# A change to a kernel

A Trainium2 kernel in Tile. Each change is traced through the code before it is run; then its result is given, and at the end why.

## The inputs

The reference program's inputs, by name, type and shape:

~~~text
L0_attn_hidden_states: float32 [2, 1024, 512]
L0_attn_Wq: float32 [512, 1024]
L0_attn_Wk: float32 [512, 1024]
L0_attn_Wv: float32 [512, 2048]
L0_attn_Wg: float32 [512, 2048]
L0_attn_Ws: float32 [512, 1024]
L0_attn_Wo: float32 [2048, 512]
L0_attn_g_norm_weight: float32 [128]
L0_ffn_w_router: float32 [2, 512]
L0_ffn_w_fc: float32 [2, 2048, 512]
L0_ffn_w_proj: float32 [2, 512, 2048]
~~~

## The kernel

This version passes the check below. Parts that the changes do not touch are left out, as marked.

~~~python
from contextlib import ExitStack
import concourse.bass as bass
import concourse.tile as tile
from concourse.ap import dram_disjoint_views
from concourse import mybir
from concourse.bass import ts
from concourse.masks import make_identity
from concourse._compat import with_exitstack
F32 = mybir.dt.float32
AF = mybir.ActivationFunctionType
ALU = mybir.AluOpType
AX = mybir.AxisListType
P = 128
B, T, D = 2, 1024, 512
NT = B * T // P
NBLK = B * T // 512
DC = D // P
# ... lines 18 to 20 left out
H, DK, DV, M = 16, 64, 128, 64
HG = 4
NG = H // HG
NPR = HG // 2
NC = T // P
# ... lines 26 to 28 left out
ROW = D + 4
NOTOK = 1 << 20
# ... lines 31 to 51 left out
):
    nc = tc.nc
    PSUM = bass.MemoryType.PSUM
    const = ctx.enter_context(tc.tile_pool(name="const", bufs=1))
    large = ctx.enter_context(tc.tile_pool(name="large", bufs=11))
    sums = ctx.enter_context(tc.tile_pool(name="sums", bufs=6))
    wpool = ctx.enter_context(tc.tile_pool(name="wq", bufs=1))
    work = ctx.enter_context(tc.tile_pool(name="work", bufs=2))
    small = ctx.enter_context(tc.tile_pool(name="small", bufs=3))
    ps2 = ctx.enter_context(tc.tile_pool(name="ps2", bufs=2, space=PSUM))
    ps1 = ctx.enter_context(tc.tile_pool(name="ps1", bufs=1, space=PSUM))
    def token_rows(ph):
        return [large_tile([P, 4, ROW], f"x{ph}_{blk}") for blk in range(NBLK)]
    def large_tile(shape, name):
        return large.tile(shape, F32, tag="big", name=name)
    def sum_tile(shape, name):
        return sums.tile(shape, F32, tag="sum", name=name)
    rows = token_rows(0)
    wrow = wpool.tile([P, P, DC, NE], F32, tag="wq", name="wrow")
# ... lines 71 to 83 left out
    causal = const.tile([P, NPR, P], F32, tag="causal", name="causal")
# ... lines 85 to 94 left out
    eps = const.tile([P, 1], F32, tag="eps", name="eps")
    nc.gpsimd.memset(eps, EPS)
    warm = const.tile([P, 1], F32, tag="warm", name="warm")
    nc.scalar.activation(warm, eps, AF.Sqrt)
    strict = const.tile([P, P], F32, tag="strict", name="strict")
    nc.gpsimd.tensor_tensor(strict, causal[:, 0, :], ident, ALU.subtract)
    wd = const.tile([P, DC, P], F32, tag="wd", name="wd")
    nc.vector.tensor_tensor(
        wd, wrow[:, :, :, 0].rearrange("p q c -> p c q"),
        wrow[:, :, :, 1].rearrange("p q c -> p c q"), ALU.subtract,
    )
    wd = wd.rearrange("p c q -> p (c q)")
    toki = const.tile([P, NT], mybir.dt.int32, tag="toki", name="toki")
    nc.gpsimd.iota(toki, pattern=[[P, NT]], base=0, channel_multiplier=1)
    tokid = const.tile([P, NT], F32, tag="tokid", name="tokid")
    nc.gpsimd.tensor_copy(tokid, toki)
    tili = const.tile([P, NT], mybir.dt.int32, tag="tili", name="tili")
    nc.gpsimd.iota(tili, pattern=[[P, NT]], base=0, channel_multiplier=0)
    tile0 = const.tile([P, NT], F32, tag="tile0", name="tile0")
    nc.gpsimd.tensor_copy(tile0, tili)
    def number_tokens(rows, blk, to):
        nc.gpsimd.tensor_copy(
            rows[blk][:, :, ROW - 1 : ROW].bitcast(mybir.dt.int32),
            toki[:, ts(to, 4)].unsqueeze(2),
# ... lines 119 to 127 stand in the diff
    nc.vector.tensor_scalar(gnh, gn, 0.5, None, ALU.mult)
    sk_st = const.tile([P, NPR, 2 * M], F32, tag="sk", name="sk")
    sv_st = const.tile([P, NPR, 2 * DV], F32, tag="sv", name="sv")
    nc.gpsimd.memset(sk_st, 0.0)
    nc.gpsimd.memset(sv_st, 0.0)
    sloti = work.tile([P, 2 * P], mybir.dt.int32, tag="e", name="sloti")
    nc.gpsimd.iota(sloti, pattern=[[1, 2 * P]], base=0, channel_multiplier=0)
    slot = work.tile([P, 2 * P], F32, tag="uT", name="slot")
    nc.gpsimd.tensor_copy(slot, sloti)
    xs = tc.dram_tile([NE * REGION, ROW], F32, name="xs")
    xs_views = dram_disjoint_views(xs, NT + NE)
# ... lines 139 to 144 stand in the diff
        return t
    def layernorm_T(src, xT, b, ph):
        for blk in range(2 * b, 2 * b + 2):
            xT[blk] = large_tile([P, DC, 512], f"xnT{ph}_{blk}")
            for j in range(4):
                nm = f"{ph}_{blk}_{j}"
                x = work.tile([P, D], F32, tag="xr", name=f"xr{nm}")
                nc.sync.dma_start(out=x, in_=src[ts(x1_block(blk) * 4 + j, P), :])
                st = small.tile([P, 6], F32, tag="bnst", name=f"bnst{nm}")
                nc.vector.bn_stats(st, x)
                mv = small.tile([P, 2], F32, tag="mv", name=f"mv{nm}")
# ... lines 156 to 159 left out
                nc.vector.tensor_scalar(x, x, mv[:, 0:1], rstd, ALU.subtract, ALU.mult)
                tp = ps1.tile([P, DC, P], F32, tag="tr", name=f"ln{nm}")
                for dc in range(DC):
                    nc.tensor.transpose(tp[:, dc, :], x[:, ts(dc, P)], ident)
                nc.scalar.copy(xT[blk][:, :, ts(j, P)], tp)
                yield
    A_TAGS = ("kET", "v", "sg", "msk")
    OP_TAGS = ((ps2, "at"), (ps2, "at"), (ps1, "ok"), (ps1, "ov"))
    def small_t(shape, tag, name, dt=F32, bufs=2):
        return small.tile(shape, dt, tag=tag, name=name, bufs=bufs)
    def load_expert(src, e, ck, name):
        t = large_tile([P, src.shape[2]], name)
        nc.sync.dma_start(
            out=t, in_=src[bass.ds(e * NHQ + ck, 1), :, :].rearrange("o p f -> p (o f)")
        )
        return t
    class Mixture:
        def __init__(self, ph, plan, split):
            self.ph, self.rows, self.split = ph, None, split
# ... lines 179 to 206 left out
        def rank(self, n):
# ... lines 208 to 223 left out
            V.tensor_tensor(r0, tokid[:, g], rp[:, 0:n], ALU.subtract)
            V.scalar_tensor_tensor(r1, rp[:, 0:n], float(REGION), r0, ALU.add, ALU.subtract)
            V.tensor_tensor(r1, r1, e1[:, g], ALU.mult)
            V.tensor_tensor(self.pos[:, g], r0, r1, ALU.add)
            rstd = rows[:, :, D + 1 : D + 2]
# ... lines 229 to 238 left out
        def count(self, name, *ns):
            total = ps1.tile([P, len(ns)], F32, tag="tr", name=f"{name}p{self.ph}")
            for i, n in enumerate(ns):
# ... lines 242 to 246 left out
        def lead_pass(self):
            V, ph, own = nc.vector, self.ph, self.own
            half = self.passes[0] * P
            total = self.count("nl", self.ranked)
            tab = small_t([P, 2], "ltab", f"ltab{ph}", mybir.dt.int32)
            self.base = small_t([P, 1], "base", f"base{ph}")
            V.tensor_scalar(tab[:, 0:1], total, float(half), None, ALU.is_ge)
            V.tensor_scalar(self.base, total, float(half), float(REGION), ALU.is_ge, ALU.mult)
            V.tensor_copy(tab[:, 1:2], self.base)
            V.tensor_scalar(own[:, 0:1], total, float(half), None, ALU.is_lt)
# ... lines 257 to 265 stand in the diff
            V.scalar_tensor_tensor(rel, self.r0, self.base, self.r1, ALU.subtract, ALU.add)
            one = work.tile([P, n, s], F32, tag="qT", name="one")
            for i in range(n):
                last = V.tensor_scalar(one[:, i, :], slot, rel[:, i : i + 1], None, ALU.is_equal)
            xT = large_tile([P, DC, s], "xsT_0")
            for half in range(2):
                pp = ps2.tile([P, 2, s], F32, tag="at", name=f"pick{half}")
                for dc in range(2):
                    for i in range(n):
                        nc.tensor.matmul(
                            pp[:, dc, :], lhsT=self.xn[i][:, ts(2 * half + dc, P)],
                            rhs=one[:, i, :], start=(i == 0), stop=(i == n - 1),
                        )
                nc.scalar.copy(xT[:, 2 * half : 2 * half + 2, :], pp)
            return xT, last
        def normalize(self):
            self.xn = []
            for i in range(self.ranked):
                row = self.rows[0][:, i, :]
                xn = work.tile([P, D], F32, tag=("og", "th")[i // 2], name=f"xn0_{i}")
                nc.vector.tensor_scalar(
                    xn, row[:, 0:D], row[:, D : D + 1], row[:, D + 1 : D + 2],
                    ALU.subtract, ALU.mult,
                )
                self.xn.append(xn)
        def load_tokens(self, ps):
            n = self.passes[ps]
            raw = large_tile([P, n, ROW], f"xs{self.ph}_{ps}")
            nc.sync.dma_start(
                out=raw,
                in_=xs[bass.ds(self.first[ps], n * P), :].rearrange("(j p) f -> p j f", p=P),
            )
            return raw
        def rest(self):
# ... lines 300 to 309 left out
            V.tensor_reduce(k, lt, AX.X, ALU.add)
            fixed = [0]
            if self.split:
                j = NPASS - 1
                fixed.append(j)
                V.tensor_tensor(own[:, j : j + 1], n1, n0, ALU.subtract)
# ... lines 316 to 318 left out
            for j in fixed:
                V.scalar_tensor_tensor(
                    k, own[:, j : j + 1], -float(self.passes[j]), k, ALU.mult, ALU.add
                )
            free = sorted(set(range(NPASS)) - set(fixed), key=lambda j: (-self.passes[j], j))
            for j in free:
                cap = float(self.passes[j])
                V.tensor_scalar(own[:, j : j + 1], k, cap, None, ALU.is_ge)
                if j != free[-1]:
                    V.scalar_tensor_tensor(k, own[:, j : j + 1], -cap, k, ALU.mult, ALU.add)
# ... lines 329 to 331 left out
            V.tensor_scalar(f0, own[:, 0:1], float(self.passes[0] * P), None, ALU.mult)
            for j in range(1, NPASS):
                start = float(self.starts[j] * P + REGION)
                V.tensor_scalar(f1, f0, -1.0, start, ALU.mult, ALU.add)
                V.scalar_tensor_tensor(f[:, j : j + 1], f0, 2.0, own[:, j : j + 1], ALU.mult, ALU.mult)
                V.scalar_tensor_tensor(
                    f[:, j : j + 1], own[:, j : j + 1], -start, f[:, j : j + 1], ALU.mult, ALU.add
                )
                V.tensor_tensor(f[:, j : j + 1], f[:, j : j + 1], f1, ALU.add)
                if j < NPASS - 1:
                    V.scalar_tensor_tensor(
                        f0, own[:, j : j + 1], float(self.passes[j] * P), f0, ALU.mult, ALU.add
# ... lines 344 to 349 stand in the diff
                for t in range(1 + e):
                    nc.sync.dma_start(
                        out=xs_views[NT + e][bass.ds(end + t * P, P), :], in_=blank
                    )
            for j in range(1, NPASS):
                self.first.append(ld(
                    tab[0:1, 2 + NPASS + j : 3 + NPASS + j],
                    min_val=0, max_val=NE * REGION - self.passes[j] * P,
                ))
                self.ex.append(ld(tab[0:1, 2 + j : 3 + j], min_val=0, max_val=1))
    def ffn(m, views):
        ph, PASSES = m.ph, m.passes
        first, ex, weight, ready = m.first, m.ex, {}, {}
        def weigh_tokens(ps, raw):
# ... lines 364 to 366 left out
            nc.vector.tensor_tensor(
                d.unsqueeze(2), raw[:, :, D + 1 : D + 2], raw[:, :, D + 2 : D + 3], ALU.mult
            )
            nc.vector.scalar_tensor_tensor(mw, d, -1.0, d, ALU.mult, ALU.min)
            nc.scalar.activation(mw, mw, AF.Exp)
            nc.vector.tensor_scalar(mw, mw, 2.0, 2.0, ALU.mult, ALU.add)
            nc.vector.reciprocal(mw, mw)
            weight[ps] = mw
        def prepare(ps, raw):
            n = PASSES[ps]
            xT = ready[ps] = large_tile([P, DC, n * P], f"xsT{ph}_{ps}")
            for j in range(n):
                xn = work.tile([P, D], F32, tag="og", name=f"xn{ph}_{ps}_{j}")
                nc.vector.tensor_scalar(
                    xn, raw[:, j, 0:D], raw[:, j, D : D + 1], raw[:, j, D + 1 : D + 2],
                    ALU.subtract, ALU.mult,
                )
                tp = ps1.tile([P, DC, P], F32, tag="tr", name=f"lt{ph}_{ps}_{j}")
# ... lines 385 to 390 left out
        def activate(h, hc, nm, psum=False):
# ... lines 392 to 394 left out
                r = work.tile([P, n], F32, tag="th", name=f"r{nm}")
# ... lines 396 to 406 left out
                hp = ps2.tile([P, n], F32, tag="pj", name=f"hp{nm}")
# ... lines 408 to 416 left out
        def token_sums(ps, xT):
            lo, hi = slice(0, 256), slice(256, 512)
            T = sum_tile([P, 3, 2, 256], f"T{ph}_{ps}")
            b12 = xT[:, 0:2, hi]
            V = nc.vector
            V.tensor_tensor(T[:, 0], b12, xT[:, 0:2, lo], ALU.subtract)
            yield
            V.tensor_tensor(T[:, 1], xT[:, 2:4, hi], T[:, 0], ALU.subtract)
            yield
            V.tensor_tensor(b12, xT[:, 2:4, hi], b12, ALU.subtract)
            yield
            V.tensor_tensor(T[:, 2], xT[:, 2:4, lo], T[:, 1], ALU.subtract)
            ready[ps, "T"] = T[:, 0], T[:, 1], b12, T[:, 2]
        def weight_sums(ps, ck, wfc):
            w = wfc.rearrange("p (k d h) -> p k d h", k=2, d=2)
            lo, hi = slice(0, 256), slice(256, 512)
            S = sum_tile([P, 3, 2, 256], f"S{ph}_{ps}_{ck}")
            a21 = w[:, 0, :, hi]
            G = nc.gpsimd
            G.tensor_tensor(S[:, 0], a21, w[:, 1, :, hi], ALU.add)
            G.tensor_tensor(S[:, 1], S[:, 0], w[:, 0, :, lo], ALU.subtract)
            G.tensor_tensor(a21, w[:, 0, :, lo], a21, ALU.subtract)
            G.tensor_tensor(S[:, 2], w[:, 1, :, lo], S[:, 1], ALU.subtract)
            return S[:, 0], S[:, 1], a21, S[:, 2]
        def output_sums(ps, ck, wp):
            w = wp.rearrange("p (k q d) -> p k q d", k=2, q=2)
            lo, hi = slice(0, 256), slice(256, 512)
            R = sum_tile([P, 3, 2, 256], f"R{ph}_{ps}_{ck}")
            b12 = w[:, 0, :, hi]
            G = nc.gpsimd
# ... lines 447 to 451 left out
        def unit_sums(ps, ck, q, a):
            nm = f"Q{ph}_{ps}_{ck}_{q}"
            if ck % 2 == 0:
                S = work.tile([P, 4, 256], F32, tag="qT", name=nm)
                S = [S[:, i, :] for i in range(4)]
            else:
                S = []
# ... lines 459 to 468 left out
        def hidden_fast(ps, ck, xT, T, wfc, S, a, sums):
# ... lines 470 to 472 left out
            for q in range(2):
                nm = f"{ph}_{ps}_{ck}_{q}"
                first, second = ts(q, P), slice(256 + q * P, 256 + (q + 1) * P)
                U = ps2.tile([P, 256], F32, tag="pj", name=f"hU{nm}")
                V = ps2.tile([P, 256], F32, tag="pj", name=f"hV{nm}")
                C = ps1.tile([P, 256], F32, tag="st", name=f"hC{nm}")
                def product(bank, left, right, start):
                    for d in range(2):
                        m.mark = nc.tensor.matmul(
                            bank, lhsT=left[:, d, :], rhs=right[:, d, :],
                            start=start and d == 0, stop=d == 1, skip_group_check=True,
                        )
                def keep(name):
                    t = work.tile([P, 256], F32, tag=name, name=f"{name}{nm}")
                    nc.scalar.copy(t, U)
                    return t
                hA = work.tile([P, 512], F32, tag="oT", name=f"hA{nm}")
                hB = work.tile([P, 512], F32, tag="oT", name=f"hB{nm}")
                product(U, w[:, 0, :, first], xT[:, 0:2, lo], True)
                p1 = keep("rC")
# ... lines 493 to 497 left out
                u2 = keep("e")
                yield
                product(U, S[2][:, :, first], T[2], False)
                u3 = keep("uT")
# ... lines 502 to 511 left out
        def send(ps, j, raw):
            tok = raw[:, j, ROW - 1 : ROW].bitcast(mybir.dt.int32)
            to, most = views[m.starts[ps] + j], NT * P - 1
            if m.split and ps == NPASS - 1:
                to, most = to[0:T, :], T - 1
# ... lines 517 to 524 left out
        def project_fast(ps, ck, a, S, wp, R, p, raw):
# ... lines 526 to 533 left out
            def product(bank, left, right, first, last):
                for t in range(2):
                    for q in range(2):
                        nc.tensor.matmul(
                            bank[:, t, :], lhsT=left(q)[:, ts(t, P)], rhs=right(q),
                            start=first and q == 0 and (t == 0 or last),
                            stop=last and q == 1, skip_group_check=True,
                        )
                        yield
            def keep(i, left, right):
                yield from product(p[i], left, right, ck == 0, ck == NHQ - 1)
            def add(i, left, right):
                bank = ps2.tile([P, 2, 256], F32, tag="at", name=f"oa{i}_{nm}")
# ... lines 547 to 558 left out
        def finish_fast(ps, p, raw):
            V, acc = nc.vector, p["sum"]
            u3 = work.tile([P, 2, 256], F32, tag="th", name=f"ou3{ph}_{ps}")
# ... lines 562 to 568 left out
            yield
            V.tensor_tensor(acc[:, 3], u3, acc[:, 3], ALU.add)
            for j in range(4):
                yield
                y = raw[:, j, 0:D].rearrange("p (c d) -> p c d", c=2)
                i = 2 * (j // 2)
                V.scalar_tensor_tensor(
                    y, acc[:, i : i + 2, j % 2, :], weight[ps][:, j : j + 1], y,
                    ALU.mult, ALU.add,
                )
                send(ps, j, raw)
        def project(ps, ck, a, wp, ops, raw):
            for j in range(PASSES[ps]):
                if ck == 0:
                    pool, tag = OP_TAGS[j]
                    ops.append(pool.tile([P, D], F32, tag=tag, name=f"op{ph}_{ps}_{j}"))
                for hc in range(HQ // P):
                    nc.tensor.matmul(
                        ops[j], lhsT=a[hc][:, ts(j, P)], rhs=wp[:, ts(hc, D)],
                        start=(ck == 0 and hc == 0), stop=(ck == NHQ - 1 and hc == HQ // P - 1),
                    )
                    yield
                if ck == NHQ - 1:
                    y = raw[:, j, 0:D]
                    nc.vector.scalar_tensor_tensor(
                        y, ops[j], weight[ps][:, j : j + 1], y, ALU.mult, ALU.add
                    )
                    send(ps, j, raw)
        def run(steps, n):
            for _ in range(n if steps else 0):
                next(steps, None)
        pending = ending = None
        for ps in range(NPASS):
            fast = PASSES[ps] == 4
# ... lines 603 to 615 stand in the diff
                if ck == (0 if ps else 2) and ps + 1 < NPASS:
                    raw_next = m.load_tokens(ps + 1)
                a, products, prep = [], [], None
                if fast:
                    S, R = weight_sums(ps, ck, wfc), output_sums(ps, ck, wp)
                    steps = hidden_fast(ps, ck, ready[ps], ready[ps, "T"], wfc, S, a, products)
                else:
                    steps = hidden(ps, ck, ready[ps], wfc, a)
                if ck == NHQ - 1 and ps + 1 < NPASS:
                    weigh_tokens(ps + 1, raw_next)
                    prep = prepare(ps + 1, raw_next)
                yield ps, ck
                early = ps == 0 and m.split
                for i, _ in enumerate(steps):
# ... lines 630 to 632 left out
                    if early and ck == 1:
                        with tc.issue_after(m.mark.ins), tc.issue_after(m.mark_dve.ins):
                            for _ in range((1, 2, 0, 0)[i]):
                                m.rank_next()
                    yield ps, ck
                if ps == 0 and ck == 0 and m.split:
                    with tc.issue_after(last.ins), tc.issue_after(m.mark.ins):
                        for _ in range(m.groups[1]):
                            m.feed()
                    with tc.issue_after(m.mark.ins), tc.issue_after(m.mark_dve.ins):
                        while m.seen < NT:
                            m.measure()
                if ps == 0 and ck == 1:
                    with tc.issue_after(m.mark.ins), tc.issue_after(m.mark_dve.ins):
                        weigh_tokens(0, raw)
                        m.rest()
                with tc.issue_after(m.mark.ins):
                    for _ in prep or ():
                        pass
                for _ in pending or ():
                    pass
                for _ in ending or ():
                    pass
                ending = None
                if ck == 0 and ps and PASSES[ps - 1] == 4:
                    ending = finish_fast(ps - 1, *before)
                    next(ending)
                if fast:
                    pending = project_fast(ps, ck, a, products, wp, R, ops, raw)
                else:
                    pending = project(ps, ck, a, wp, ops, raw)
            before = ops, raw
            if ps + 1 < NPASS:
                raw = raw_next
        for _ in pending:
            pass
        if fast:
            for _ in finish_fast(ps, ops, raw):
                pass
    class Unit:
        pass
# ... lines 674 to 680 stand in the diff
            self.rows[blk] = large_tile([P, 4, ROW], f"x{self.ph}_{blk}")
            for j in range(4):
                nc.sync.dma_start(
# ... lines 684 to 787 stand in the diff
                u.qT = prev.qT
                return
            u.qT = work.tile([P, NPR, 512], F32, tag="qT", name=f"qT{u.nm}")
            for pr in range(NPR):
                pj = ps2.tile([P, 512], F32, tag="pj", name=f"pq{u.nm}_{pr}")
# ... lines 793 to 799 stand in the diff
        def transpose_keys_slots(u):
            tp = ps1.tile([P, 2 * NPR, P], F32, tag="tr", name=f"tk{u.nm}")
            for pr in range(NPR):
                nc.tensor.transpose(tp[:, pr, :], u.k[:, ts(pr, P)], ident)
                nc.tensor.transpose(tp[:, NPR + pr, :], u.E[:, ts(pr, P)], ident)
            u.kET = work.tile([P, 2 * NPR, P], F32, tag="kET", name=f"kET{u.nm}", bufs=3)
            nc.scalar.copy(u.kET, tp)
        def masked_products(u, name, lT, rT):
            m = work.tile([P, HG, P], F32, tag="msk", name=f"{name}{u.nm}", bufs=3)
            for j in range(2):
                r = slice(j * 64, (j + 1) * 64)
                pp = ps2.tile([P, NPR, P], F32, tag="at", name=f"{name}p{u.nm}_{j}")
# ... lines 812 to 816 left out
                nc.vector.tensor_tensor(m[:, ts(j, NPR), :], pp, causal[:, 0:NPR, :], ALU.mult)
            return m
        def scores(u):
            u.A = masked_products(
                u, "A", u.kET[:, 0:NPR, :], u.qT[:, :, ts(u.c % 4, P)]
            )
        def running_sum(u, prev):
            u.CT = work.tile([P, NPR, P], F32, tag="CT", name=f"CT{u.nm}")
            for pr in range(NPR):
                nc.vector.tensor_tensor_scan(
                    u.CT[:, pr, :], ones, u.kET[:, NPR + pr, :],
                    prev.CT[:, pr, P - 1 : P] if u.c else 0.0, ALU.mult, ALU.add,
                )
            u.rC = work.tile([P, NPR, P], F32, tag="rC", name=f"rC{u.nm}")
            nc.vector.reciprocal(u.rC, u.CT)
        def slot_scores(u):
            op = ps2.tile([P, NPR, P], F32, tag="at", name=f"ok{u.nm}")
# ... lines 834 to 878 left out
            tp = ps1.tile([P, NPR, P], F32, tag="tr", name=f"tu{u.nm}")
# ... lines 880 to 887 left out
        def outputs(u):
# ... lines 889 to 905 left out
            nc.vector.tensor_tensor(ms, ms, u.rs, ALU.mult)
            nc.vector.tensor_tensor(ms, ms, u.rs, ALU.mult)
            nc.scalar.activation(ms, ms, AF.Sqrt, bias=eps, scale=1.0 / DV)
            nc.vector.reciprocal(ms, ms)
            nc.vector.tensor_tensor(ms, ms, u.rs, ALU.mult)
            sg = u.sg.rearrange("p (h v) -> p h v", h=HG)
            u.gated = nc.gpsimd.tensor_tensor(sg, sg, ms.to_broadcast([P, HG, DV]), ALU.mult)
            u.og = work.tile([P, HG, DV], F32, tag="og", name=f"og{u.nm}")
            nc.vector.tensor_tensor(u.og, op, sg, ALU.mult)
        def update_value_state(u):
            if u.c == NC - 1:
                return
            sp = ps1.tile([P, NPR, DV], F32, tag="st", name=f"svp{u.nm}")
            for h in range(HG):
                j = h % 2
                nc.tensor.matmul(
                    sp[j * M : (j + 1) * M, h // 2, :],
                    lhsT=u.E[:, ts(h, M)], rhs=u.v[:, ts(h, DV)], start=True, stop=True,
                )
            for j in range(2):
                r, v = slice(j * M, (j + 1) * M), ts(j, DV)
# ... lines 927 to 929 left out
                else:
                    nc.vector.tensor_tensor(st, sp[r, :, :], st, ALU.add)
        def transpose_out(u):
            tp = ps1.tile([P, HG, P], F32, tag="tr", name=f"to{u.nm}")
            for h in range(HG):
                nc.tensor.transpose(tp[:, h, :], u.og[:, h, :], ident)
            u.oT = work.tile([P, HG, P], F32, tag="oT", name=f"oT{u.nm}")
            nc.scalar.activation(u.oT, tp, AF.Copy, scale=gnh)
        def project_out(u):
            tag = "at" if u.i >= NT - 2 and u.g == NG - 1 else "pj"
# ... lines 940 to 946 stand in the diff
            nc.vector.tensor_tensor(x, pj, x, ALU.add)
            if u.g == NG - 1:
                then.feed()
        units = []
        for b in range(B):
            for g in range(NG):
                for c in range(NC):
                    u = Unit()
                    u.g, u.b, u.c = g, b, c
                    u.i = b * NC + c
                    u.blk = u.i // 4
                    u.nm = f"_{g}_{u.i}"
                    u.n = len(units)
# ... lines 960 to 975 stand in the diff
            old = units[i - 2] if i >= 2 else None
            def step():
                if not cur:
                    next(then_steps)
# ... lines 980 to 987 stand in the diff
            if old:
# ... lines 989 to 994 stand in the diff
            if old:
                project_out(old)
            step()
            if mid:
                update_key_state(mid)
                slot_weights(mid)
            if cur:
# ... lines 1002 to 1021 stand in the diff
                running_sum(cur, mid)
                queries(cur, mid)
                scores(cur)
                if cur.g == NG - 1 and cur.b == 0:
# ... lines 1026 to 1031 stand in the diff
                    elif cur.c == 3:
                        next(then_steps)
    first_mixture = Mixture(0, FIRST, True)
    last_mixture = Mixture(2, LAST, False)
    att = Attention(1)
    first_mixture.rows = rows
    for i in range(FIRST[1][0]):
# ... lines 1039 to 1051 stand in the diff
    attention(att, last_mixture, last_steps)
    for _ in last_steps:
        pass
def kernel(**inputs):
    import numpy as np
    import concourse.bacc as bacc
    from concourse.bass_utils import run_bass_kernel_spmd
    a = {k.removeprefix("L0_"): np.asarray(v) for k, v in inputs.items()}
    def columns(w, per):
        return w.reshape(DC, P, -1, per).transpose(2, 1, 0, 3)
    fc = a["ffn_w_fc"].reshape(NE, NHQ, HQ, DC, P).transpose(0, 1, 4, 3, 2)
    proj = a["ffn_w_proj"].reshape(NE, D, NHQ, HQ // P, P).transpose(0, 2, 4, 3, 1)
    ks = np.concatenate(
        [columns(a["attn_Wk"], HG * DK), columns(a["attn_Ws"], HG * M)], axis=3
    )
    laid = {
        "x": a["attn_hidden_states"].reshape(NT, P, D),
        "w_fc": fc.reshape(NE * NHQ, P, DC * HQ),
        "w_proj": proj.reshape(NE * NHQ, P, HQ // P * D),
        "w_router": a["ffn_w_router"].reshape(NE, DC, P).transpose(2, 1, 0).reshape(P, DC * NE),
        "w_q": columns(a["attn_Wq"], HG * DK).reshape(NG, P, -1),
        "w_ks": ks.reshape(NG, P, -1),
        "w_v": columns(a["attn_Wv"], HG * DV).reshape(NG, P, -1),
        "w_g": columns(a["attn_Wg"], HG * DV).reshape(NG, P, -1),
        "w_o": a["attn_Wo"].reshape(NG, HG, DV, D).transpose(0, 2, 1, 3).reshape(NG, P, -1),
# ... lines 1077 to 1080 left out
    for name, v in laid.items():
        v = np.ascontiguousarray(v)
        arrays[f"in_{name}_dram"] = v
        args.append(
            nc.dram_tensor(f"in_{name}_dram", v.shape, mybir.dt.from_np(v.dtype), kind="ExternalInput").ap()
        )
    args.append(nc.dram_tensor("out_0_dram", (NT, P, D), F32, kind="ExternalOutput").ap())
# ... lines 1088 to 1091 left out
~~~

## The check

Each version is built for the chip and then run in the instruction-level simulator with its race detector on. The run must end, and the outputs must be finite and agree with the reference within bounds. A version can fail by a data race, a semaphore race, a deadlock, NaN or inf, wrong values, a read of memory that it has not written, or a refusal by the build. The simulator fills memory that was never written with NaN and refuses most reads of bytes that still belong to an earlier tile. Tile gives a tile its slot at its first write; tiles of one tag take their slots in the order in which the code first writes them, while other ready work may be reordered; a deadlock over slots is found when the kernel is built.

## Change 1, to the kernel above

~~~diff
--- before.py
+++ after.py
@@ -119,9 +119,6 @@
         )
     for blk in range(NBLK):
         number_tokens(rows, blk, x1_block(blk))
-    blank = const.tile([P, ROW], F32, tag="blank", name="blank")
-    nc.gpsimd.memset(blank[:, 0 : ROW - 1], 0.0)
-    nc.gpsimd.memset(blank[:, ROW - 1 : ROW].bitcast(mybir.dt.int32), NOTOK)
     gn = const.tile([P, 1], F32, tag="gn", name="gn")
     nc.sync.dma_start(out=gn, in_=g_norm)
     gnh = const.tile([P, 1], F32, tag="gnh", name="gnh")
@@ -139,6 +136,8 @@
     x1 = tc.dram_tile([NT * P, D], F32, name="x1")
     x1_views = dram_disjoint_views(x1, NSLOT // P)
     out_views = dram_disjoint_views(out.rearrange("n p d -> (n p) d"), NSLOT // P)
+    vg_sums = [tc.dram_tile([P, 2 * 4 * 512], F32, name=f"vgs{g}") for g in range(NG)]
+    ks_sums = [tc.dram_tile([P, 2 * 4 * 256], F32, name=f"kss{g}") for g in range(NG)]
     def load_w(src, name):
         t = large_tile([P, src.shape[1]], name)
         nc.sync.dma_start(out=t, in_=src)
@@ -257,9 +256,16 @@
             ld = nc.sync.value_load
             self.ex = [ld(tab[0:1, 0:1], min_val=0, max_val=1)]
             self.first = [ld(tab[0:1, 1:2], min_val=0, max_val=REGION)]
-            self.wfc0 = load_expert(w_fc, self.ex[0], 0, f"wfc{ph}_0_0")
-            self.wp0 = load_expert(w_proj, self.ex[0], 0, f"wp{ph}_0_0")
-            self.raw0 = self.load_tokens(0)
+            load = lambda: load_expert(w_fc, self.ex[0], 0, f"wfc{ph}_0_0")
+            if self.split:
+                self.wfc0 = load()
+                self.load_outer()
+                self.raw0 = self.load_tokens(0)
+            else:
+                self.raw0 = self.load_tokens(0)
+                self.wfc0 = load()
+        def load_outer(self):
+            self.wp0 = load_expert(w_proj, self.ex[0], 0, f"wp{self.ph}_0_0")
         def pick(self):
             V, n, s = nc.vector, self.ranked, self.passes[0] * P
             rel = small_t([P, n], "rel", "rel")
@@ -344,6 +350,9 @@
                     )
             V.tensor_scalar(tab[:, 2 : 2 + NPASS], own, -1.0, 1.0, ALU.mult, ALU.add)
             V.tensor_copy(tab[:, 3 + NPASS :], f[:, 1:])
+            blank = sum_tile([P, ROW], f"blank{ph}")
+            nc.gpsimd.memset(blank[:, 0 : ROW - 1], 0.0)
+            nc.gpsimd.memset(blank[:, ROW - 1 : ROW].bitcast(mybir.dt.int32), NOTOK)
             ld = nc.sync.value_load
             for e in range(NE):
                 end = ld(tab[0:1, e : e + 1], min_val=e * REGION, max_val=e * REGION + NT * P)
@@ -603,13 +612,15 @@
             ops = {} if fast else []
             for ck in range(NHQ):
                 if ps == 0 and ck == 0:
-                    wfc, wp, raw = m.wfc0, m.wp0, m.raw0
+                    wfc, raw = m.wfc0, m.raw0
                     if m.split:
                         m.normalize()
                         ready[0], last = m.pick()
                     else:
                         for _ in prepare(0, raw):
                             pass
+                        m.load_outer()
+                    wp = m.wp0
                 else:
                     wfc = load_expert(w_fc, ex[ps], ck, f"wfc{ph}_{ps}_{ck}")
                     wp = load_expert(w_proj, ex[ps], ck, f"wp{ph}_{ps}_{ck}")
@@ -674,7 +685,7 @@
     class Attention:
         def __init__(self, ph):
             self.ph, self.rows, self.xT = ph, [None] * NBLK, [None] * NBLK
-            self.weights, self.vg, self.sums = {}, {}, {}
+            self.vg, self.ks, self.q, self.o = {}, {}, {}, {}
         def norm(self, b):
             return layernorm_T(x1, self.xT, b, self.ph)
         def load_rows(self, blk):
@@ -684,104 +695,169 @@
                     out=self.rows[blk][:, j, 0:D], in_=x1[ts(x1_block(blk) * 4 + j, P), :]
                 )
             number_tokens(self.rows, blk, blk)
-        def group_weights(self, b, g):
-            if (b, g) not in self.weights:
-                wq = wpool.tile([P, DC * HG * DK], F32, tag="wq", name=f"wq{b}_{g}")
-                wks = load_w(w_ks[g], f"wks{b}_{g}")
-                nc.sync.dma_start(out=wq, in_=w_q[g])
-                wv, wg = self.value_gate_weights(b, g)
-                self.weights[b, g] = wks, wq, wv, wg, load_w(w_o[g], f"wo{b}_{g}")
-            return self.weights[b, g]
-        def value_gate_weights(self, b, g):
-            if (b, g) not in self.vg:
-                self.vg[b, g] = load_w(w_v[g], f"wv{b}_{g}"), load_w(w_g[g], f"wg{b}_{g}")
-            return self.vg[b, g]
-        def group_sums(self, b, g):
-            wv, wg = (
-                w.rearrange("p (k d n) -> p k d n", k=2, d=2) for w in self.value_gate_weights(b, g)
-            )
-            T = [sum_tile([P, 3, 512], f"G{b}_{g}_{d}") for d in range(2)]
-            self.sums[b, g] = wv, wg, T
+        def weight_sums(self):
             G = nc.gpsimd
-            for d in range(2):
-                b12 = wg[:, 0, d]
-                G.tensor_tensor(T[d][:, 0], b12, wv[:, 0, d], ALU.subtract)
+            def sums(b11, b12, b21, b22, T):
+                G.tensor_tensor(T[:, 0], b12, b11, ALU.subtract)
                 yield
-                G.tensor_tensor(T[d][:, 1], wg[:, 1, d], T[d][:, 0], ALU.subtract)
+                G.tensor_tensor(T[:, 1], b22, T[:, 0], ALU.subtract)
                 yield
-                G.tensor_tensor(b12, wg[:, 1, d], b12, ALU.subtract)
+                G.tensor_tensor(b12, b22, b12, ALU.subtract)
                 yield
-                G.tensor_tensor(T[d][:, 2], wv[:, 1, d], T[d][:, 1], ALU.subtract)
+                G.tensor_tensor(T[:, 2], b21, T[:, 1], ALU.subtract)
                 yield
+            def store(to, T, t3):
+                nc.sync.dma_start(out=to[:, 0:2], in_=T[:, 0:2])
+                nc.sync.dma_start(out=to[:, 2], in_=t3)
+                nc.sync.dma_start(out=to[:, 3], in_=T[:, 2])
+            done = None
+            for g in range(NG):
+                for d in range(2):
+                    w = large_tile([P, 4, 512], f"gw{g}_{d}")
+                    for i, src in enumerate((w_v, w_g)):
+                        nc.sync.dma_start(
+                            out=w[:, 2 * i : 2 * i + 2, :],
+                            in_=src[g].rearrange("p (k d n) -> p k d n", k=2, d=2)[:, :, d, :],
+                        )
+                    if done:
+                        store(*done)
+                    T = sum_tile([P, 3, 512], f"G{g}_{d}")
+                    yield from sums(w[:, 0], w[:, 2], w[:, 1], w[:, 3], T)
+                    to = vg_sums[g].rearrange("p (t d n) -> p t d n", t=4, d=2)[:, :, d, :]
+                    done = to, T, w[:, 2]
+            for g in range(NG):
+                w = load_w(w_ks[g], f"kw{g}").rearrange("p (k d n c) -> p k d n c", k=2, d=2, n=2)
+                store(*done)
+                T = sum_tile([P, 3, 2, 256], f"K{g}")
+                yield from sums(w[:, 0, :, 0], w[:, 0, :, 1], w[:, 1, :, 0], w[:, 1, :, 1], T)
+                done = ks_sums[g].rearrange("p (t d c) -> p t d c", t=4, d=2), T, w[:, 0, :, 1]
+            store(*done)
+        def load_values_gates(self, b, g):
+            nm = f"{b}_{g}"
+            sums = vg_sums[g].rearrange("p (h t d n) -> p h t d n", h=2, t=2, d=2)
+            T = []
+            wv = load_w(w_v[g], f"wv{nm}").rearrange("p (k d n) -> p k d n", k=2, d=2)
+            for h in range(2):
+                T.append(large_tile([P, 2, 2, 512], f"vgT{h}_{nm}"))
+                nc.sync.dma_start(out=T[h], in_=sums[:, h])
+                if h == 0:
+                    b22 = sum_tile([P, 2, 512], f"wg{nm}")
+                    nc.sync.dma_start(
+                        out=b22, in_=w_g[g].rearrange("p (k d n) -> p k d n", k=2, d=2)[:, 1]
+                    )
+            self.vg[b, g] = wv[:, 0], wv[:, 1], b22, T[0][:, 0], T[0][:, 1], T[1][:, 0], T[1][:, 1]
+        def load_keys_slots(self, b, g):
+            nm = f"{b}_{g}"
+            w = w_ks[g].rearrange("p (k d n c) -> p k d n c", k=2, d=2, n=2)
+            B = sum_tile([P, 3, 2, 256], f"wks{nm}")
+            for k in range(2):
+                nc.sync.dma_start(out=B[:, k], in_=w[:, k, :, 0])
+            T = large_tile([P, 4, 2, 256], f"ksT{nm}")
+            nc.sync.dma_start(out=T, in_=ks_sums[g].rearrange("p (t d c) -> p t d c", t=4, d=2))
+            nc.sync.dma_start(out=B[:, 2], in_=w[:, 1, :, 1])
+            self.ks[b, g] = B[:, 0], B[:, 1], B[:, 2], T[:, 0], T[:, 1], T[:, 2], T[:, 3]
+        def load_queries(self, b, g):
+            self.q[b, g] = wpool.tile([P, DC * HG * DK], F32, tag="wq", name=f"wq{b}_{g}")
+            nc.sync.dma_start(out=self.q[b, g], in_=w_q[g])
+        def load_outputs(self, b, g):
+            self.o[b, g] = load_w(w_o[g], f"wo{b}_{g}")
     def attention(att, then, then_steps):
         rows, xT = att.rows, att.xT
         then.rows = rows
-        def project_tokens(u, w, name):
-            pj = ps2.tile([P, 512], F32, tag="pj", name=f"{name}{u.nm}")
-            for dc in range(DC):
+        def product(bank, left, right, start):
+            for d in range(2):
                 nc.tensor.matmul(
-                    pj, lhsT=xT[u.blk][:, dc, ts(u.c % 4, P)], rhs=w[:, ts(dc, 512)],
-                    start=(dc == 0), stop=(dc == DC - 1),
-                )
-            return pj
-        def keys_slots(u):
-            pj = project_tokens(u, u.wks, "pks")
-            u.k = work.tile([P, HG * DK], F32, tag="k", name=f"k{u.nm}")
-            nc.scalar.copy(u.k, pj[:, 0 : HG * DK])
-            u.E = work.tile([P, HG * M], F32, tag="E", name=f"E{u.nm}", bufs=3)
-            nc.vector.tensor_scalar(u.E, pj[:, HG * DK :], -32.0, 32.0, ALU.max, ALU.min)
-            nc.scalar.activation(u.E, u.E, AF.Exp)
+                    bank, lhsT=left[:, d], rhs=right[:, d],
+                    start=start and d == 0, stop=d == 1, skip_group_check=True,
+                )
+        def halves(u):
+            x = xT[u.blk]
+            t0, t1 = (ts(v.c % 4, P) for v in (u, units[u.n + 1]))
+            return x[:, 0:2, t0], x[:, 2:4, t0], x[:, 0:2, t1], x[:, 2:4, t1]
+        def token_sums(u):
+            a11, a12, a21, a22 = halves(u)
+            u.S = S = sum_tile([P, 4, 2, P], f"X{u.nm}")
+            V = nc.vector
+            V.tensor_tensor(S[:, 0], a21, a22, ALU.add)
+            V.tensor_tensor(S[:, 1], S[:, 0], a11, ALU.subtract)
+            V.tensor_tensor(S[:, 2], a11, a21, ALU.subtract)
+            V.tensor_tensor(S[:, 3], a12, S[:, 1], ALU.subtract)
         def values_gates(u):
             pair = u, units[u.n + 1]
-            wv, wg, T = att.sums[u.b, u.g]
-            x = xT[u.blk]
-            t0, t1 = (ts(v.c % 4, P) for v in pair)
-            S = sum_tile([P, 4, 2, P], f"X{u.nm}")
+            B11, B21, B22, T1, T2, T3, T4 = att.vg[u.b, u.g]
+            a11, a12, a21, a22 = halves(u)
             U = ps1.tile([P, 512], F32, tag="ok", name=f"U{u.nm}")
-            def product(bank, left, right, start):
-                for d in range(2):
-                    nc.tensor.matmul(
-                        bank, lhsT=left[:, d, :], rhs=right(d),
-                        start=start and d == 0, stop=d == 1, skip_group_check=True,
-                    )
-            def keep(tag, name):
+            def keep(bank, tag, name):
                 t = work.tile([P, 512], F32, tag=tag, name=f"{name}{u.nm}")
-                nc.scalar.copy(t, U)
+                nc.scalar.copy(t, bank)
                 return t
             def out(tag, v):
                 return work.tile([P, 512], F32, tag=tag, name=f"{tag}{v.nm}", bufs=3)
-            V = nc.vector
-            product(U, x[:, 0:2, t0], lambda d: wv[:, 0, d], True)
-            p1 = keep("th", "p1")
-            V.tensor_tensor(S[:, 0], x[:, 0:2, t1], x[:, 2:4, t1], ALU.add)
-            V.tensor_tensor(S[:, 1], S[:, 0], x[:, 0:2, t0], ALU.subtract)
-            V.tensor_tensor(S[:, 2], x[:, 0:2, t0], x[:, 0:2, t1], ALU.subtract)
-            V.tensor_tensor(S[:, 3], x[:, 2:4, t0], S[:, 1], ALU.subtract)
+            def gate(v, bank, other):
+                v.sg = out("sg", v)
+                nc.vector.tensor_tensor(v.sg, bank, other, ALU.add)
+                th = work.tile([P, HG * DV], F32, tag="th", name=f"th{v.nm}")
+                nc.scalar.activation(th, v.sg, AF.Tanh, scale=0.5)
+                nc.vector.scalar_tensor_tensor(v.sg, th, 1.0, v.sg, ALU.add, ALU.mult)
+            product(U, a11, B11, True)
+            p1 = keep(U, "th", "p1")
+            token_sums(u)
             C = ps2.tile([P, 512], F32, tag="pj", name=f"C{u.nm}")
-            product(C, x[:, 2:4, t0], lambda d: wv[:, 1, d], True)
-            pair[0].v = out("v", pair[0])
-            V.tensor_tensor(pair[0].v, C, p1, ALU.add)
-            yield
-            product(U, S[:, 1], lambda d: T[d][:, 1], False)
-            u2 = keep("xr", "u2")
-            yield
-            product(U, S[:, 2], lambda d: wg[:, 0, d], False)
-            u3 = keep("th", "u3")
-            C = ps2.tile([P, 512], F32, tag="pj", name=f"V{u.nm}")
-            product(C, S[:, 0], lambda d: T[d][:, 0], True)
-            pair[1].sg = out("sg", pair[1])
-            V.tensor_tensor(pair[1].sg, C, u3, ALU.add)
-            yield
-            product(U, x[:, 2:4, t1], lambda d: T[d][:, 2], False)
+            product(C, a12, B21, True)
+            u.v = out("v", u)
+            nc.vector.tensor_tensor(u.v, C, p1, ALU.add)
+            yield
+            V = ps2.tile([P, 512], F32, tag="pj", name=f"V{u.nm}")
+            product(V, u.S[:, 0], T1, True)
+            p5 = keep(V, "th", "p5")
+            product(U, u.S[:, 1], T2, False)
+            u2 = keep(U, "xr", "u2")
+            yield
+            product(V, u.S[:, 3], B22, False)
+            gate(u, V, u2)
+            yield
+            product(U, u.S[:, 2], T3, False)
+            gate(pair[1], U, p5)
+            yield
+            product(U, a22, T4, False)
             pair[1].v = out("v", pair[1])
             nc.scalar.copy(pair[1].v, U)
-            product(C, S[:, 3], lambda d: wg[:, 1, d], False)
-            pair[0].sg = out("sg", pair[0])
-            V.tensor_tensor(pair[0].sg, C, u2, ALU.add)
-            for v in pair:
-                th = work.tile([P, HG * DV], F32, tag="th", name=f"th{v.nm}")
-                nc.scalar.activation(th, v.sg, AF.Tanh, scale=0.5)
-                V.scalar_tensor_tensor(v.sg, th, 1.0, v.sg, ALU.add, ALU.mult)
+            yield
+        def keys_slots(u):
+            pair = u, units[u.n + 1]
+            B11, B21, B22, T1, T2, T3, T4 = att.ks[u.b, u.g]
+            a11, a12, a21, a22 = halves(u)
+            bank = ps2.tile([P, 2, 256], F32, tag="pj", name=f"kU{u.nm}")
+            U, V = bank[:, 0], bank[:, 1]
+            def keep(bank, tag):
+                t = work.tile([P, 256], F32, tag=tag, name=f"{tag}{u.nm}", bufs=1)
+                nc.scalar.copy(t, bank)
+                return t
+            def key(v):
+                v.k = work.tile([P, HG * DK], F32, tag="k", name=f"k{v.nm}")
+                return v.k
+            def slot(v, bank, other):
+                v.E = work.tile([P, HG * M], F32, tag="E", name=f"E{v.nm}", bufs=3)
+                nc.vector.tensor_tensor(v.E, bank, other, ALU.add)
+                nc.vector.tensor_scalar(v.E, v.E, -32.0, 32.0, ALU.max, ALU.min)
+                nc.scalar.activation(v.E, v.E, AF.Exp)
+            product(U, a11, B11, True)
+            p1 = keep(U, "kp")
+            C = ps2.tile([P, 256], F32, tag="pj", name=f"kC{u.nm}")
+            product(C, a12, B21, True)
+            nc.vector.tensor_tensor(key(u), C, p1, ALU.add)
+            product(V, u.S[:, 0], T1, False)
+            p5 = keep(V, "kv")
+            product(U, u.S[:, 1], T2, False)
+            u2 = keep(U, "ku")
+            product(V, u.S[:, 3], B22, False)
+            slot(u, V, u2)
+            yield
+            product(U, u.S[:, 2], T3, False)
+            slot(pair[1], U, p5)
+            yield
+            product(U, a22, T4, False)
+            nc.scalar.copy(key(pair[1]), U)
             yield
         def queries(u, prev):
             if u.c % 4:
@@ -793,7 +869,7 @@
                 for dc in range(DC):
                     c0 = dc * HG * DK + pr * P
                     nc.tensor.matmul(
-                        pj, lhsT=u.wq[:, c0 : c0 + P], rhs=xT[u.blk][:, dc, :],
+                        pj, lhsT=att.q[u.b, u.g][:, c0 : c0 + P], rhs=xT[u.blk][:, dc, :],
                         start=(dc == 0), stop=(dc == DC - 1),
                     )
                 nc.scalar.mul(u.qT[:, pr, :], pj, DK ** -0.5)
@@ -940,7 +1016,7 @@
             pj = ps2.tile([P, D], F32, tag=tag, name=f"po{u.nm}")
             for h in range(HG):
                 nc.tensor.matmul(
-                    pj, lhsT=u.oT[:, h, :], rhs=u.wo[:, ts(h, D)],
+                    pj, lhsT=u.oT[:, h, :], rhs=att.o[u.b, u.g][:, ts(h, D)],
                     start=(h == 0), stop=(h == HG - 1),
                 )
             x = rows[u.blk][:, u.c % 4, 0:D]
@@ -960,16 +1036,15 @@
                     units.append(u)
         n = len(units)
         norm = att.norm(1)
-        ahead = group = None
+        ahead = keys = None
         def project_ahead(i):
             nonlocal ahead
             if ahead is None and i % 2 and i + 1 < n:
-                u = units[i + 1]
-                ahead = values_gates(u)
+                ahead = values_gates(units[i + 1])
             if ahead is not None:
                 next(ahead)
-        project_ahead(-1)
-        project_ahead(-1)
+        for _ in range(3):
+            project_ahead(-1)
         for i in range(n + 2):
             cur = units[i] if i < n else None
             mid = units[i - 1] if 1 <= i <= n else None
@@ -980,8 +1055,11 @@
             if mid:
                 slot_scores(mid)
             if cur:
-                cur.wks, cur.wq, _, _, cur.wo = att.group_weights(cur.b, cur.g)
-                keys_slots(cur)
+                if i % 2:
+                    project_ahead(i)
+                else:
+                    keys = keys_slots(cur)
+                    next(keys)
             step()
             if mid:
                 slot_softmax(mid)
@@ -989,6 +1067,8 @@
                 transpose_out(old)
             if cur:
                 project_ahead(i)
+                if i % 2 == 0:
+                    next(keys)
             step()
             if mid:
                 transpose_u(mid)
@@ -1002,20 +1082,11 @@
                 project_ahead(i)
                 if i % 2 == 0:
                     ahead = None
+                    next(keys)
             step()
             if mid:
                 outputs(mid)
                 update_value_state(mid)
-                if mid.c == 1:
-                    group = None
-                    if mid.n + NC < n:
-                        v = units[mid.n + NC]
-                        att.value_gate_weights(v.b, v.g)
-                        group = att.group_sums(v.b, v.g)
-                if 2 <= mid.c < 6 and group:
-                    with tc.issue_after(mid.gated.ins):
-                        next(group)
-                        next(group)
             step()
             if cur:
                 transpose_keys_slots(cur)
@@ -1026,6 +1097,16 @@
                     next(norm)
                 if cur.g == 0 and cur.c in (1, 2):
                     att.load_rows(2 * cur.b + cur.c - 1)
+                if cur.c >= 4 and cur.n + NC < n:
+                    v = units[cur.n + NC]
+                    if cur.c == 4:
+                        att.load_queries(v.b, v.g)
+                    elif cur.c == 5:
+                        att.load_values_gates(v.b, v.g)
+                    elif cur.c == 6:
+                        att.load_keys_slots(v.b, v.g)
+                    else:
+                        att.load_outputs(v.b, v.g)
                 if cur.g == NG - 1 and cur.b == B - 1:
                     if cur.c == 1:
                         then.lead_pass()
@@ -1039,13 +1120,17 @@
         first_mixture.feed()
     first_mixture.lead_pass()
     norm = att.norm(0)
+    weight_steps = att.weight_sums()
     for ps, ck in ffn(first_mixture, x1_views):
         if ps == NPASS - 1 and ck == 3:
             with tc.issue_after(first_mixture.mark_dve.ins):
                 next(norm, None)
-            if (0, 0) not in att.sums:
-                for _ in att.group_sums(0, 0):
-                    pass
+            if (0, 0) not in att.vg:
+                for load in (att.load_values_gates, att.load_keys_slots, att.load_queries, att.load_outputs):
+                    load(0, 0)
+        many = 1 if ps == 0 and ck == 3 else (0, 0, 2, 0, 1, 0)[ps] if ck < 3 else 0
+        for _ in range(many):
+            next(weight_steps, None)
     for _ in norm:
         pass
     last_steps = ffn(last_mixture, out_views)
~~~

### Trace

1. The diff in order.
 - `blank` moves from `const` to a `sum` tile in `rest`.
 - DRAM tiles `vgs{g}` and `kss{g}` are added.
 - `lead_pass` reorders its loads; the non-split mixture loads `wp0` from `ffn`, after `prepare`.
 - `Attention` gets `weight_sums` (gpsimd sums stored to DRAM) and four loaders (tags `big`, `sum`, `wq`).
 - `values_gates` becomes five steps (PSUM `ok`, `pj`).
 - `keys_slots` becomes a three-step pair generator with U and V in one `pj` bank and new tags `kp`, `kv`, `ku`.
 - `queries` and `project_out` read dictionaries.
 - The unit loop gets new call places and prefetches at c = 4 to 7; the first `ffn` loop drives `weight_steps`.

2. Algebra. `sums` gives T1 = b12-b11, T2 = b22-T1, T3 = b22-b12 (in place over b12), T4 = b21-T2. `token_sums` gives S1 = a21+a22, S2 = S1-a11, S3 = a11-a21, S4 = a12-S2.
 In `values_gates`, c11 = a11·b11 + a12·b21 goes to `u.v`. U then adds S2·T2 (`u2`); V = S1·T1 (`p5`) plus S4·b22, and with `u2` gives c12 for `gate(u)`. U adds S3·T3, and with `p5` gives c22. U then adds a22·T4, giving c21. These are the Winograd identities with T4 negated. `keys_slots` forms the same four, with keys as column half 0 and slots as half 1.

3. Layout. The load order makes `w[:, 0..3]` = wv k0, wv k1, wg k0, wg k1, and `sums(w[:, 0], w[:, 2], w[:, 1], w[:, 3], T)` matches (b11, b12, b21, b22). `store` puts T1, T2 at t = 0, 1, T3 at 2, T4 at 3. The read as `(h t d n)` gives T[0] = T1, T2 and T[1] = T3, T4. For keys, `B[:, 0]`, `B[:, 1]`, `B[:, 2]` are k0 keys, k1 keys, k1 slots: b11, b21, b22. Every `big` tile here is 2048 floats, under [P, 4, 516]. Indices agree.

4. Are all sums stored before `load_values_gates(0, 0)`? The generator yields 4·2·4 + 4·4 = 48 times, so 49 calls are needed for the last store. The tuple `(1, 2, 0, 0)[i]` suggests four steps per ck in pass 0, hence five `ffn` yields. Pass 0 ck 3 gives 5; pass 2 gives 3·5·2 = 30; pass 4 gives 15: 50 calls. The bodies of `hidden` are left out, but a count of 50 against 49 looks fitted; the loads come only in the last pass at ck 3.

5. Shared PSUM bank. `bank = ps2.tile([P, 2, 256], ...)` is exactly 2 KiB. Only U's first product has `start`; V's first has `False`. The Trainium skill's PSUM page says the first flag clears the bits of the whole bank on the written quadrants, and a later write without it overwrites where the bit is clear. V thus overwrites at d = 0 and adds at d = 1. No second `start` hits the bank while U or V is open; `kC` is another tile. `keep(V, "kv")` before S4·b22 is a read of a partial sum, ordered by Tile. Legal.

6. `pj` has two slots. Odd i: C is done in the first call; V lives from the second to the third, with `project_out(old)` between: two. Even i: `kU` and `kC`, then `kU` with `project_out`, and `kU` ends before `queries`. The even-i value steps use only U in `ok`. It fits.

7. Work tags. At i = 2k+1, `sg` holds 2k, 2k+1, 2k+2: three of three, and `outputs(mid)` frees 2k without needing a later one. At i = 2k+2 it holds 2k+1, 2k+2, 2k+3. `v` behaves the same. `E` holds 2k-1, 2k, 2k+1. `k` has two slots: `key(pair[1])` runs in the third call, after `update_key_state(mid)` is emitted, so k(2k-1) can go. `th` holds `p5` and one tanh tile. No cycle.

8. Call counts. The three initial calls plus two at i = 0 make five yields; afterwards an odd i makes three and the next even i two. Keys get three calls at even i. `u.S` is written in the first value step, before `keys_slots(u)`; pair[1].k and .E exist by the end of the even i.

9. `big`, steady state: rows 2, xT 2, wv, T0, T1, ksT, wo = 9. At c = 5, wv' and T0' make 11; T1' waits. The current T0 ends with the (6,7) steps of i = 5 and the current T1 with those of i = 6, which take no later `big` tile, and X for (6,7) was emitted before the loads. ksT' at c = 6 and wo' at c = 7 then fit. In the last group of b = 0, `norm` adds two xT tiles, but block 0 is free after i = 2; later loads wait for i = 6 only. wq' at c = 4 follows the last `queries` of its group.

10. Last group, c = 3: is there a cycle through `wp0`? Live are rows 2, xT_3, five weights, raw0, wfc0, xsT = 11, so `wp0` waits. If pass 0 is fast, R of `output_sums` needs `wp0`, and X(6,7), emitted at i = 5, follows R in tag `sum`. T0, T1, ksT and xT_3 all need X(6,7). Rows of block 2 need `project_out` of c = 3, whose `pj` tile follows V(6,7), again X(6,7). That would close the cycle, leaving `wv`.

11. `wv` is a tile of its own, read only by `product(U, a11, B11, True)` and `product(C, a12, B21, True)`. Both lie in the first value step, take no S, and their `ok`, `th` and `pj` tiles precede V(6,7). So `wv` is released, `wp0` gets its slot, R is written, X(6,7) follows. `sum` then holds wg, wks, X(4,5), T, S, R = 6, and X(4,5) ends in keys at i = 4. The cycle is broken.

12. `sum` elsewhere. In the last mixture's ck 1, T, two S/R pairs and `blank` make six; the older S and R end without `blank`. In pass 1 a pending G leaves five, and T, R, S, R need four. `blank` is fully memset on gpsimd before its DMAs, with its integer column last as before.

13. Space: three tags of 1 KiB added, `blank` (2064 bytes) removed from `const`; about 1 KiB more per partition. The total cannot be formed. The operands are legal: gpsimd touches SBUF only, each VectorE add has at most one PSUM input, and PSUM goes out through engine copies.

14. No fault is found. The riskiest access is the deferred `wp0` load into a full `big` tag; it is closed by `wv[:, 0], wv[:, 1]` being last read in the first value step. What remains open is the left-out pass table and step counts behind steps 4 and 10. The forecast is a pass.

Verdict before the run: it passes the check (chance of passing: 80 in 100).

### Result

The version passed the check. It also gave the right result on a Trainium2 chip.

## Why change 1 passed

A near version deadlocked:

~~~text
DeadlockException: Deadlock detected!
Tile xsT2_0_12100 (needed by I-12108, InstTensorCopy from kernel.py::389) is waiting for a slot of tag 'big' of pool 'large' (bufs=11); all of that tag's slots are held by ksT1_3_11378, vgT0_1_3_11225, vgT1_1_3_11229, wfc2_0_0_11810, wo1_3_11511, wp2_0_0_11812, wv1_3_11223, x1_2_8400, x1_3_8550, xnT1_3_7565, xs2_0_11814.
Tile xn2_0_2_12117 (needed by I-12118, InstTensorScalarPtr from kernel.py::382) is waiting for a slot of tag 'og' of pool 'work' (bufs=2); all of that tag's slots are held by og_3_10_12070, xn2_0_1_12109.
[cut]
~~~

From that version to this one:

~~~diff
--- before.py
+++ after.py
@@ -257,7 +257,14 @@
             self.ex = [ld(tab[0:1, 0:1], min_val=0, max_val=1)]
             self.first = [ld(tab[0:1, 1:2], min_val=0, max_val=REGION)]
-            self.wfc0 = load_expert(w_fc, self.ex[0], 0, f"wfc{ph}_0_0")
-            self.wp0 = load_expert(w_proj, self.ex[0], 0, f"wp{ph}_0_0")
-            self.raw0 = self.load_tokens(0)
+            load = lambda: load_expert(w_fc, self.ex[0], 0, f"wfc{ph}_0_0")
+            if self.split:
+                self.wfc0 = load()
+                self.load_outer()
+                self.raw0 = self.load_tokens(0)
+            else:
+                self.raw0 = self.load_tokens(0)
+                self.wfc0 = load()
+        def load_outer(self):
+            self.wp0 = load_expert(w_proj, self.ex[0], 0, f"wp{self.ph}_0_0")
         def pick(self):
             V, n, s = nc.vector, self.ranked, self.passes[0] * P
@@ -606,5 +613,5 @@
             for ck in range(NHQ):
                 if ps == 0 and ck == 0:
-                    wfc, wp, raw = m.wfc0, m.wp0, m.raw0
+                    wfc, raw = m.wfc0, m.raw0
                     if m.split:
                         m.normalize()
@@ -613,4 +620,6 @@
                         for _ in prepare(0, raw):
                             pass
+                        m.load_outer()
+                    wp = m.wp0
                 else:
                     wfc = load_expert(w_fc, ex[ps], ck, f"wfc{ph}_{ps}_{ck}")
~~~

The easiest place to break is the eleven-slot tag `big` in the last group, when the last mixture starts beside attention. In the near version `lead_pass` wrote `wfc0`, `wp0` and `raw0` before `prepare(0, raw)`. The message lists exactly those three (`wfc2_0_0_11810`, `wp2_0_0_11812`, `xs2_0_11814`) with five attention weight tiles, `x1_2`, `x1_3` and `xnT1_3`: 11 of 11. `xsT2_0` then has no slot.

The attention tiles cannot be released. `xn2_0_2` waits in `og` behind `og_3_10` and `xn2_0_1`. Likely the single `tr` slot is held by a `prepare` transpose whose copy needs `xsT2_0`, so `transpose_out` of unit 10 is stuck too; the printed part of the message does not name it.

Here `m.load_outer()` stands after the `prepare` loop. `xsT2_0` is first written before `wp0` and takes the eleventh slot; `prepare` drains and frees `og`. Now `wp0` waits, but `wv` can still end: its last reads are `product(U, a11, B11, True)` and `product(C, a12, B21, True)` of the pair (6,7), in the first value step.

The deciding rule is the check's: tiles of one tag take slots at their first writes, in code order. The message supplies the holders.

The trace in hindsight. Steps 10 and 11 decided it: 2 rows, one xT, five weights, `raw0`, `wfc0` and `xsT` recount to 11, the message's holders with `xsT` in place of `wp2_0_0`, and `wv` is the tile that can still be freed. The trace did not follow the `og` tiles that `prepare` shares with attention, where the near version also stuck.

Step 4's 50 calls against 49 rest on a guessed four steps per chunk. Steps 10 to 12 assume the left-out pass table, and step 13 forms no space total. The pass shows that the stores precede the loads in this build, that the slots resolve and that the space fits; the exact call count is not printed.

To carry over. When loads and a prepared tile share one full tag, write out the slot holders at that point and check that the tile which others depend on is first written before a load that can wait. Then check that some holder ends without that load.
